# A change to a kernel

A Trainium2 kernel in raw Bass. Each change is traced through the code before it is run; then its result is given, and at the end why.

## The inputs

From the reference program:

~~~python
kernel_name = 'mk_adj_preln_d2_adj_r2_a82a8f'
~~~

The reference program's inputs, by name, type and shape:

~~~text
x: float32 [4096, 256]
adj: float32 [4096, 4096]
L0_gnn_ptr: int32 [33]
L0_gnn_Wq: float32 [256, 256]
L0_gnn_bq: float32 [256]
L0_gnn_Wk: float32 [256, 256]
L0_gnn_bk: float32 [256]
L0_gnn_Wv: float32 [256, 256]
L0_gnn_bv: float32 [256]
L1_gnn_W: float32 [256, 256]
~~~

## The kernel

This version passes the check below. Parts that the changes do not touch are left out, as marked.

~~~python
import math
import concourse.bass as bass
from concourse import mybir
from contextlib import ExitStack
from dataclasses import dataclass
F32 = mybir.dt.float32
BF16 = mybir.dt.bfloat16
F32R = mybir.dt.float32r
I32 = mybir.dt.int32
ALU = mybir.AluOpType
ACT = mybir.ActivationFunctionType
AX = mybir.AxisListType
P = 128
LN_EPS = 1e-5
FAR = -1.0e6
# ... lines 16 to 19 left out
PUSHED_OUT = 1.0e30
UPPER_BANK = (5, 0)
# ... lines 22 to 25 left out
class Step:
# ... lines 27 to 30 left out
    def plus(self, d):
        over = (self.par + d) // 2
        return Step(self.n + d, self.m + over, (self.par + d) % 2, (self.mp + over) % 2)
    def tile(self, half):
        return self.m + half * self.par
def step_at(n):
    return Step(n, n // 2, n % 2, (n // 2) % 2)
def graph_layers_kernel(nc, x, adj, ptr, Wq, bq, Wk, bk, Wv, bv, W, out):
    N, D = x.shape
    T = N // P
    HT = T // 2
    KD = D // P
    CH = 512
    BPC = CH // P
    NG = N // CH
    HALF = N // 2
    HC = HALF // CH
    NPTR = ptr.shape[0]
    QD = 4
    RB = P // QD
    QC = N // QD
    NQ = 4
    CC = QC // NQ
    KB = CC // RB
    PAIRS = HT // 2
    BATCH_END = (PAIRS // 2, PAIRS)
    XW = D + 2
    HALFWAY = HT // 2
    FIRST_CHUNKS = ([(t, q) for t in range(4) for q in range(2)] + [(t, q) for q in range(2, NQ) for t in range(2)]
                    + [(t, q) for t in range(2, 4) for q in range(2, NQ)])
    FIRST = len(FIRST_CHUNKS)
# ... lines 62 to 64 left out
    adj_t = adj.rearrange("(t p) n -> t p n", p=P)
# ... lines 66 to 68 left out
    with ctx:
        def sb(name, shape, dt=F32):
            return ctx.enter_context(nc.sbuf_tensor(name, shape, dt))
        def sem(name):
            return ctx.enter_context(nc.semaphore(name))
        x1_dram = nc.dram_tensor("x1_scratch", [N, XW], F32, kind="Internal").ap()
        x1_pairs = x1_dram.rearrange("(i j p) d -> i p j d", j=2, p=P)[:, :, :, 0:D]
        x1_halves = x1_dram.rearrange("(h s p) d -> s p h d", p=P, h=2)
# ... lines 77 to 104 left out
        tot = sb("tot", [P, 2])
        bn1 = sb("bn1", [P, 2, 6])
        mv1 = sb("mv1", [P, 2, 2])
# ... lines 108 to 116 left out
        size = sb("size", [P, 2, 2])
        norms_in = sb("norms_in", [P, T, 2])
# ... lines 119 to 125 stand in the diff
            return nc.alloc_sbuf_tensor_at(name, shape, dt, offset=region[where] + offset)
        values = place("values", [P, T, XW], "values")
        qx = place("qx", [P, T, XW], "qx")
        graph_row = place("graph_row", [P, N], "graph", dt=BF16)
        xin = place("xin", [P, 2, BPC, D], "adjL", N * 4)
# ... lines 131 to 137 stand in the diff
                words *= n
            first = next(small)
            for _ in range(-(-words // P) - 1):
                next(small)
# ... lines 142 to 160 stand in the diff
        q_lo = place("q_lo", [P, KD, P], "small", stage_at + KD * P * 4, F32R)
        keysU_hi = place("keysU_hi", [P, KD, HALF], "keys", 0, F32R)
        keysU_lo = place("keysU_lo", [P, KD, HALF], "keys", KD * HALF * 4, F32R)
# ... lines 164 to 168 left out
        adjL = place("adjL", [P, 2, N], "adjL")
        adjU = place("adjU", [P, N], "adjU")
# ... lines 171 to 174 left out
        product = place("product", [P, T, XW], "low")
        X_hi = place("X_hi", [P, T, XW], "qx", 0, F32R)
        X_lo = place("X_lo", [P, T, XW], "low", 0, F32R)
# ... lines 178 to 184 stand in the diff
        res = place("res", [P, T, XW], "adjU")
        x1_all = place("x1_all", [P, T, D], "keys")
# ... lines 187 to 189 left out
        BATCH_COLS = [(slice(None), slice(None), slice(first, end)) for first, end in
                      zip((0,) + BATCH_END, BATCH_END)]
        msq_slots = quarters(point_sq[:, 2])
        pair_sq = point_sq[:, 0:2].rearrange("p a (u m) -> p a u m", u=QD)
# ... lines 194 to 199 left out
        adjL_t = adjL[:, :, :].rearrange("p a (t c) -> p a t c", c=P)
# ... lines 201 to 206 left out
        bank = [bank0[:, :], bank12[:, 0:CH], bank12[:, CH:2 * CH], bank34[:, 0:CH], bank34[:, CH:2 * CH],
# ... lines 208 to 235 left out
        s_v = sem("values_copied")
        s_window = sem("adj_upper_window_in")
        s_beside = sem("adj_upper_rest_in")
        s_adjL = [sem("adj_lower_in0"), sem("adj_lower_in1")]
        s_xt = [sem("x_pair_in0"), sem("x_pair_in1")]
        s_x1_out = sem("x1_stored")
        s_q = sem("queries_staged")
        s_qk = sem("scores_in_psum")
        s_qk_used = sem("scores_read")
        s_seen = sem("waits_carried_for_reduces")
        s_sync_seen = sem("waits_carried_for_addresses")
# ... lines 247 to 252 left out
        s_expL = sem("lower_exp_done")
        s_pT_ps = sem("exp_turned")
        s_pT = sem("turned_exp_copied")
        s_pv = sem("group_of_values_summed")
# ... lines 257 to 263 stand in the diff
        s_pushed = sem("far_part_ready_and_block_pushed_out")
        s_early = sem("early_points_ready")
# ... lines 266 to 278 left out
        s_msq = sem("squares_of_pair_kept")
        s_scale = sem("scales_of_batch_ready")
        s_edge = sem("last_columns_ready")
        s_hi = sem("points_high_ready")
# ... lines 283 to 299 left out
        def wait(eng, s, value):
            if not isinstance(value, int) or value > 0:
                eng.wait_ge(s, value)
# ... lines 303 to 318 left out
        def is_step(s, value):
            n = s.n if isinstance(s, Step) else s
            return isinstance(n, int) and n == value
        def after(s, value):
            n = s.n if isinstance(s, Step) else s
            return not isinstance(n, int) or n > value
# ... lines 325 to 332 left out
        def _(sp):
# ... lines 334 to 350 left out
            def x_pair(s):
                wait(sp, s_x1, 2 * s.n - 2)
# ... lines 353 to 359 stand in the diff
                    norms_of(m, a, s_norms[1] if isinstance(m, int) and m >= BATCH_END[0] else s_norms[0])
            def norms_of(m, a, back):
                with nc.allow_non_contiguous_dma(reason="two words of each point"):
                    sp.dma_start(norms_slots[a * RB:(a + 1) * RB, :, m, :], x1_norms[a, m, :, :, D:D + 2])\
                      .then_inc(back, 16)
            def mean_adj(t, to, arrived):
                for a in (0, 2, 1, 3):
                    sp.dma_start(to[a * RB:(a + 1) * RB], adj_q[t, a]).then_inc(arrived, 16)
            sp.wait_ge(s_fast, 1)
            flag = sp.value_load(fast[0:1, 0:1], min_val=0, max_val=1)
            with sp.If(flag > 0):
                sp.dma_start(adjU[:, HALF:N], adj_t[HT][:, HALF:N]).then_inc(s_window, 16)
                sp.dma_start(adjU[:, 0:HALF], adj_t[HT][:, 0:HALF]).then_inc(s_beside, 16)
                sp.dma_start(adjL[:, 0], adj_t[0]).then_inc(s_adjL[0], 16)
                sp.wait_ge(s_v_ps, 2 * NG)
                def step(s):
                    nxt = s.plus(1)
# ... lines 377 to 396 stand in the diff
                mean_adj(1, first_adj[1], d_adj_1)
# ... lines 398 to 409 stand in the diff
                    x_pair(s)
                    for slot in range(2):
                        wait(sp, s_pT_ps, (2 * s.n + slot) * NG)
                        sp.dma_start(adjL[:, 0], adj_t[s.tile(HALFWAY) + HT * slot]).then_inc(g_adj, 16)
                    x1_store(s)
                steps(sp, pair)
                for m in range(PAIRS):
                    norms_back(m, HT)
                sp.wait_ge(s_mx, HT)
                for t, arrived in enumerate((d_adj[0], d_adj_1, d_adj[1], d_adj_3)):
                    mean_adj(t, first_adj[t], arrived)
            def mean_adj_next(t, par):
                sp.wait_ge(d_turned, place_of(t, NQ - 1) + 1)
# ... lines 423 to 443 left out
        def _(pool):
# ... lines 445 to 468 left out
            def points_whole(pieces):
                pool.wait_ge(s_scale, 1)
                for m, u in pieces:
                    t = u * PAIRS + m
                    always(pool)
                    pool.tensor_scalar(product[:, t, 0:D], product[:, t, 0:D], 0.0, v[8][:, t:t + 1], ALU.add, ALU.mult)
                    pool.drain()
                    pool.tensor_copy(X_hi[:, t, 0:D], product[:, t, 0:D])
# ... lines 477 to 493 stand in the diff
                    last = pool.tensor_tensor(res[:, t, 0:D], res[:, t, 0:D], x1_all[:, t, :], ALU.add)
                    if t % BPC == BPC - 1:
                        last.then_inc(s_out_first, 1)
            with pool.If(flag > 0):
                def stage_pair(s):
                    wait(pool, s_qk, (HC + 1) * s.n)
                    stage(s.tile(HALFWAY) + HT)
                    stage_low(s.tile(HALFWAY))
                def mask_lower(s):
                    low = s.tile(HALFWAY)
                    pool.wait_ge(s_adjL[s.par], turns(s))
                    always(pool)
# ... lines 506 to 518 stand in the diff
                    if is_step(s, HT - 2):
                        points_whole(EARLY_PIECES[:BEFORE_LAST])
# ... lines 521 to 535 left out
            with pool.Else():
                def pair(s):
                    for slot in range(2):
                        wait(pool, g_qk, NG * (2 * s.n + slot))
# ... lines 540 to 545 left out
        def _(pe):
# ... lines 547 to 559 left out
            def turn_h(g, par):
                pe.wait_ge(s_norm, g + 1)
                wait(pe, s_hT, KD * g)
# ... lines 563 to 574 left out
            def project(g, par):
                pe.wait_ge(s_hT, KD * (g + 1))
                for w in range(2):
                    for h in range(KD):
                        i = w * KD + h
                        wait(pe, s_kq, 4 * g + i - 3)
                        if i == 0:
                            wait(pe, s_grow, g)
# ... lines 583 to 622 left out
            def product(s, turned_so_far, b=7):
# ... lines 624 to 725 left out
            with pe.Else():
                pe.wait_ge(s_v, 2 * NG)
                def pair(s):
                    for slot in range(2):
# ... lines 730 to 744 left out
                        for c in range(NG):
# ... lines 746 to 751 left out
                            if c == 0:
                                wait(pe, s_x1, n - 1)
# ... lines 754 to 769 left out
        def _(act):
# ... lines 771 to 773 left out
            def relu_h(g, par):
                act.wait_ge(s_hT_ps, g + 1)
                wait(act, s_v_ps, 2 * g - 2)
                for k in range(KD):
                    act.activation(hT_hi[:, par, k, :], bank[k][:, :], ACT.Relu).then_inc(s_hT_hi, 1)
# ... lines 779 to 796 left out
            def project(g, par):
# ... lines 798 to 803 left out
                act.copy(graph_row[:, g * CH:(g + 1) * CH], bank[2][:, :]).then_inc(s_grow, 1)
            deviation(0)
            for n in range(3):
                act.wait_ge(s_wt_ps, n + 1)
                act.copy(wT_hi[:, n].rearrange("p k d -> p (k d)"), bank[2 + n][:, :]).then_inc(s_wt_hi, 1)
# ... lines 809 to 813 left out
            def cent_copy(s, b=7):
                act.wait_ge(s_cT_ps, s.n + 1)
                act.copy(centT[:, s.mp].rearrange("p k u (h a) c -> p h a (k u) c", a=2)[:, :, s.par],
                         bank[b][:, :].rearrange("p (h n c) -> p h n c", h=2, c=RB)).then_inc(s_cT, 1)
            def cent_squares(s):
                act.wait_ge(s_cent, 2 * s.n + 2)
# ... lines 820 to 826 stand in the diff
                kept = 2 + 2 * s.par
                act.wait_ge(s_mx_ps, s.n + 1)
                always(act)
                for slot in range(2):
                    act.activation(junk[:, 2 + slot], bank[b][:, slot * D:(slot + 1) * D], ACT.Square,
                                   accum_out=sq2[:, kept + slot:kept + slot + 1])
                act.copy(to[:, two, s.m, 0:D], bank[b][:, :].rearrange("p (h d) -> p h d", h=2)).then_inc(s_mx, 1)
                act.drain()
                act.copy(msq_slots[:, two, s.m], sq2[:, kept:kept + 2]).then_inc(s_msq, 1)
            done = [0]
# ... lines 837 to 848 stand in the diff
                act.activation(quarters(v[2][:, :])[c], quarters(v[3][:, :])[c], ACT.Ln, bias=ones[:, 0:1])
                act.activation(quarters(v[5][:, :])[c], quarters(v[3][:, :])[c], ACT.Ln, scale=-1.0,
                               bias=ones[:, 0:1]).then_inc(s_fa, 1)
            def point_tanh(batch):
                c = BATCH_COLS[batch]
                asked()
                act.activation(quarters(v[3][:, :])[c], quarters(v[3][:, :])[c], ACT.Tanh).then_inc(s_fa, 1)
            def adj_high(n, q=0):
                act.wait_ge(d_turned, n + 1)
                wait(act, d_mm, n - 3)
                act.copy(adjT_hi[n_slot(n, q)][:, :, :].rearrange("p k c -> p (k c)"), turned[n_slot(n, q)])\
                   .then_inc(d_hi, 1)
            act.wait_ge(s_fast, 1)
            flag = act.value_load(fast[0:1, 0:1], min_val=0, max_val=1)
            def mean_part():
# ... lines 864 to 869 left out
                def mean_out(t, par):
                    act.wait_ge(d_mm, place_of(t, NQ - 1) + 1)
                    bank_of_t = first_mean_bank[t] if isinstance(t, int) and t < 4 else mean_bank[par]
                    act.copy(res[:, t, :], bank_of_t[:, 0:XW]).then_inc(d_nom, 1)
                def mean_squares(t, odd, ready):
                    kept = 6 * odd
                    act.wait_ge(d_r, ready)
                    act.activation(junk[:, 0], res[:, t, 0:D], ACT.Square, scale=rec[:, bass.ds(t, 1)],
                                   accum_out=sq2[:, kept:kept + 1])
                    act.activation(res[:, t, 0:D], res[:, t, 0:D], ACT.Relu, scale=turn[:, bass.ds(t, 1)])
                    act.drain()
                    act.activation(junk[:, 1], res[:, t, 0:D], ACT.Square, accum_out=sq2[:, kept + 1:kept + 2])
                    act.drain()
# ... lines 883 to 895 stand in the diff
                for t in range(2):
# ... lines 897 to 921 left out
            with act.If(flag > 0):
                def exp_upper_rest(s):
                    act.wait_ge(s_maxU, s.n + 1)
                    act.activation(adjU[:, 0:HALF], adjU[:, 0:HALF], ACT.Exp, scale=2.0 * FAR,
                                   bias=neg_top[:, s.par, 1:2], accum_out=esum[:, s.par, 1, 0:1]).then_inc(s_expB, 1)
                def exp_upper(s):
                    act.activation(scores[:, s.par, :], scores[:, s.par, :], ACT.Exp, scale=2.0,
                                   bias=neg_top[:, s.par, 1:2], accum_out=esum[:, s.par, 1, 1:2]).then_inc(s_expU, 1)
                def exp_own(s):
                    act.wait_ge(s_maxL, s.n + 1)
                    act.activation(own[:, s.par, :], own[:, s.par, :], ACT.Exp, scale=2.0,
                                   bias=neg_top[:, s.par, 0:1], accum_out=esum[:, s.par, 0, 1:2]).then_inc(s_own, 1)
                def exp_lower(s):
                    act.activation(adjL[:, s.par], adjL[:, s.par], ACT.Exp, scale=2.0 * FAR,
                                   bias=neg_top[:, s.par, 0:1], accum_out=esum[:, s.par, 0, 0:1]).then_inc(s_expL, 1)
                def step(s):
                    last_step = is_step(s, HT - 1)
                    for c in range(HC + 1):
# ... lines 940 to 942 left out
                        elif c == 2 and after(s, 2):
# ... lines 944 to 950 stand in the diff
                        width = CH if c < HC else P
                        act.wait_ge(s_pT_ps, (HC + 1) * s.n + c + 1)
                        wait(act, s_pv, (HC + 1) * s.n + c - 1)
                        act.copy(probT[:, b].rearrange("p j c -> p (j c)")[:, 0:width], bank[3 + b][:, 0:width])\
                           .then_inc(s_pT, 1)
                        if c == 2 and not last_step:
# ... lines 957 to 967 stand in the diff
                        cent_copy(s.plus(-1))
                    if not last_step:
                        if after(s, 0):
                            cent_squares(s.plus(-1))
# ... lines 972 to 980 stand in the diff
                exp_lower(step_at(0))
# ... lines 982 to 995 stand in the diff
                    for slot in range(2):
                        n = 2 * s.n + slot
                        act.wait_ge(g_max, n + 1)
                        act.activation(adjL[:, 0, :], adjL[:, 0, :], ACT.Exp, scale=2.0, bias=neg_top[:, s.par, slot:slot + 1],
                                       accum_out=esum[:, s.par, slot, 0:1]).then_inc(g_exp, 1)
                        for c in range(NG):
                            act.wait_ge(s_pT_ps, NG * n + c + 1)
                            wait(act, s_pv, NG * n + c - 1)
# ... lines 1004 to 1011 left out
                act.drain()
# ... lines 1013 to 1024 stand in the diff
            def statistics(g, par):
# ... lines 1026 to 1040 left out
            def low_h(g, par):
                for k in range(KD):
                    dve.wait_ge(s_hT_hi, KD * g + k + 1)
                    dve.scalar_tensor_tensor(out=hT_lo[:, par, k, :], in0=bank[k][:, :], scalar=0.0,
                                             in1=hT_hi[:, par, k, :].bitcast(F32), op0=ALU.max,
# ... lines 1046 to 1052 stand in the diff
            dve.tensor_copy(row_no[:, :], row_no_i[:, :])
            dve.wait_ge(s_ident, 3)
# ... lines 1055 to 1089 left out
            def diagonal(g):
                wait(dve, s_grow_ps, g - 1)
# ... lines 1092 to 1096 left out
            def project(g, par):
# ... lines 1098 to 1102 left out
                if gu >= 0:
                    for h in range(KD):
                        dve.wait_ge(s_kq, 4 * g + KD + h + 1)
                        dve.scalar_tensor_tensor(out=keysU_lo[:, h, gu * CH:(gu + 1) * CH], in0=bank[2 + KD + h][:, :],
                                                 scalar=bqk[:, 1, h:h + 1],
                                                 in1=keysU_hi[:, h, gu * CH:(gu + 1) * CH].bitcast(F32),
                                                 op0=ALU.add, op1=ALU.subtract).then_inc(s_key_lo, 1)
                if g < NG - 1:
                    low_h(g + 1, 1 - par)
                for b in range(2):
                    dve.wait_ge(s_v_ps, 2 * g + b + 1)
                    dve.tensor_tensor(val_v[:, g, 2 * b:2 * b + 2, 0:D], bank[6 + b][:, :].rearrange("p (j d) -> p j d", j=2),
# ... lines 1115 to 1141 stand in the diff
                taken[0] += 1
                dve.wait_ge(s_fa, taken[0])
            def ts(o, a, s1, s2, op0, op1=ALU.bypass):
                last = dve.tensor_scalar(o, a, s1, s2, op0, op1) if s2 is not None else dve.tensor_scalar(o, a, s1, None, op0)
                return last
            def tt(o, a, b, op):
                return dve.tensor_tensor(o, a, b, op)
            def artanh_start(a, t1, t2):
# ... lines 1150 to 1154 left out
                tt(t1, t1, t2, ALU.mult).then_inc(s_f, 1)
# ... lines 1156 to 1174 left out
            Vh = [quarters(a[:, :]) for a in v]
            def points_norms(batch):
                c = BATCH_COLS[batch]
                v0, v3, v4 = (Vh[i][c] for i in (0, 3, 4))
                both, most = pair_sq[:, :, :, c[2]], pair_roots[:, :, :, c[2]]
                function_done()
                dve.reciprocal(v0, quarters(roots[:, 0])[c])
                dve.drain()
                tt(both, most, v0.unsqueeze(1).to_broadcast([P, 2, QD, BATCH_END[batch] - c[2].start]), ALU.mult)
                dve.drain()
# ... lines 1185 to 1204 stand in the diff
                dve.drain()
                tt(v1, most[:, 1], both[:, 0], ALU.mult)
# ... lines 1207 to 1243 stand in the diff
                c = BATCH_COLS[batch]
                v6, v7 = (Vh[i][c] for i in (6, 7))
                dve.drain()
                ts(v7, v6, 1e-15, -1.0, ALU.max, ALU.add)
                dve.drain()
                dve.tensor_copy(quarters(X_hi[:, :, D])[c], v7)
                dve.drain()
                tt(quarters(X_lo[:, :, D])[c], v7, quarters(X_hi[:, :, D])[c].bitcast(F32), ALU.subtract)\
                    .then_inc(s_edge, 1)
            def points_low(m):
                for u in range(QD):
                    t = u * PAIRS + m
                    dve.wait_ge(s_hi, (m - BATCH_END[0]) * QD + u + 1)
                    dve.scalar_tensor_tensor(out=X_lo[:, t, 0:D], in0=product[:, t, 0:D], scalar=v[8][:, t:t + 1],
                                             in1=X_hi[:, t, 0:D].bitcast(F32), op0=ALU.mult,
                                             op1=ALU.subtract).then_inc(s_lo, 1)
            def adj_turn(t, par, q, n):
                early = isinstance(t, int) and t < 4
                if q == 0 and early:
                    dve.wait_ge((d_adj[0], d_adj_1, d_adj[1], d_adj_3)[t], 16 * QD)
                elif q == 0:
                    dve.wait_ge(d_adj[par], 16 * QD * (t // 2) if isinstance(t, int) else 8 * QD * t - 8 * QD * par)
# ... lines 1266 to 1269 left out
            def adj_low(n, q=0):
                hi = adjT_hi[n_slot(n, q)][:, :, :].rearrange("p k c -> p (k c)").bitcast(F32)
                dve.wait_ge(d_hi, n + 1)
                dve.tensor_tensor(adjT_lo[n_slot(n, q)][:, :, :].rearrange("p k c -> p (k c)"), turned[n_slot(n, q)],
                                  hi, ALU.subtract).then_inc(d_lo, 1)
# ... lines 1275 to 1279 left out
            def mean_part():
                def finish_root(c):
                    ts(mean_sq[:, 0, c], mean_sq[:, 1, c], -1.0, 1.0, ALU.mult, ALU.add)
                    dve.drain()
                    ts(mean_sq[:, 0, c], mean_sq[:, 0, c], EPS, None, ALU.max).then_inc(s_f, 1)
# ... lines 1285 to 1302 left out
                def finish_scaled(c):
# ... lines 1304 to 1311 left out
                    ts(V[1][:, c], V[1][:, c], EPS, None, ALU.max).then_inc(s_f, 1)
# ... lines 1313 to 1326 left out
                def mean_scales(t, tiles, ready):
# ... lines 1328 to 1341 left out
                    tt(turn[:, cols], turn[:, cols], rec[:, cols], ALU.mult).then_inc(d_r, tiles)
# ... lines 1343 to 1366 left out
                adj_low(4)
                points_ratio(1)
# ... lines 1369 to 1375 stand in the diff
                points_low(4)
                adj_low(7)
# ... lines 1378 to 1399 left out
            with dve.If(flag > 0):
                def scores_upper(s, between=None):
# ... lines 1402 to 1409 stand in the diff
                                                 in0=adjU[:, HALF + c * CH:HALF + (c + 1) * CH],
                                                 in1=bank[1 + (s.par * (HC + 1) + c) % 2][:, :], scale=1.0,
                                                 scalar=-3.0e38, op0=ALU.add, op1=ALU.max,
                                                 accum_out=mx[:, c:c + 1]).then_inc(s_qk_used, 1)
                def scores_lower(s):
                    dve.drain()
                    dve.wait_ge(s_same, s.n + 1)
                    dve.wait_ge(s_qk, (HC + 1) * s.n + HC + 1)
# ... lines 1418 to 1430 left out
                def maximum_lower(s):
                    dve.wait_ge(s_adjL[s.par], turns(s))
                    dve.wait_ge(s_pushed, s.n + 1)
                    dve.drain()
                    wait(dve, s_pT_ps, (HC + 1) * (s.n - 1))
# ... lines 1436 to 1440 left out
                def sums(s):
                    dve.wait_ge(s_expL, s.n + 1)
                    dve.tensor_tensor(tot[:, :], esum[:, s.par, :, 0], esum[:, s.par, :, 1], ALU.add)
                    dve.drain()
# ... lines 1445 to 1461 stand in the diff
                        scores_lower(s.plus(1))
# ... lines 1463 to 1478 stand in the diff
                maximum_upper(step_at(0))
                maximum_lower(step_at(0))
# ... lines 1481 to 1492 stand in the diff
                    for slot in range(2):
                        n = 2 * s.n + slot
                        dve.wait_ge(g_adj, 16 * n + 16)
                        for c in range(NG):
# ... lines 1497 to 1502 left out
                            dve.tensor_tensor(near_c[:, :], mask_c[:, :], bank[1 + c % 2][:, :], ALU.mult).then_inc(g_qk_used, 1)
# ... lines 1504 to 1523 left out
                        attend(NG * n + NG, s, slot, 5 + slot)
                    centre(s)
# ... lines 1526 to 1532 stand in the diff
                adj_low(0)
# ... lines 1534 to 1554 left out
~~~

## The check

Each version is built for the chip and then run in the instruction-level simulator with its race detector on. The run must end, and the outputs must be finite and agree with the reference within bounds. A version can fail by a data race, a semaphore race, a deadlock, NaN or inf, wrong values, a read of memory that it has not written, or a refusal by the build. The simulator fills memory that was never written with NaN and refuses most reads of bytes that still belong to an earlier tile.

## Change 1, to the kernel above

~~~diff
--- before.py
+++ after.py
@@ -119,7 +119,7 @@
         region, at = {}, -(-nc.sbuf_base // 32) * 32
         for name, size_b in (("keys", 2 * KD * HALF * 4), ("low", HT * XW * 4), ("values", T * XW * 4), ("qx", T * XW * 4),
                              ("graph", N * 2), ("adjL", 2 * N * 4), ("scores", 2 * HALF * 4),
-                             ("adjU", N * 4), ("small", 55 * P * 4)):
+                             ("adjU", N * 4), ("small", 57 * P * 4)):
             region[name] = at
             at += -(-size_b // 32) * 32
         def place(name, shape, where, offset=0, dt=F32):
@@ -131,7 +131,7 @@
         w_raw = place("w_raw", [P, 3, KD, D], "scores")
         counts = place("counts", [P, T, NPTR], "adjU")
         border_eq = place("border_eq", [P, HT, NPTR], "adjL")
-        small = iter(range(0, 55 * P * 4, P * 4))
+        small = iter(range(0, 57 * P * 4, P * 4))
         def place_small(name, shape, dt=F32):
             words = 1
             for n in shape[1:]:
@@ -142,19 +142,17 @@
             return place(name, shape, "small", first, dt)
         probT = place_small("probT", [P, 2, BPC, P])
         xt = place_small("xt", [P, 2, 2, D])
-        x1 = place_small("x1", [P, 2, XW])
+        x1 = place_small("x1", [P, 2, 2, XW])
         cent = place_small("cent", [P, 2, D])
         centT_at = next(small)
-        small = iter(range(centT_at + 2 * KD * QD * P * 4, 55 * P * 4, P * 4))
+        small = iter(range(centT_at + 2 * KD * QD * P * 4, 57 * P * 4, P * 4))
         centT = place("centT", [P, 2, KD, QD, QD, RB], "small", centT_at)
         bv_row = place("bv_row", [P, 2, D], "small", centT_at)
         diag = place("diag", [P, 2, CH], "small", centT_at + 2 * D * 4, BF16)
         own = place_small("own", [P, 2, P])
         same = place_small("same", [P, 2, P])
-        factor = place_small("factor", [P, P])
         far_part = place_small("far_part", [P, P])
         near_part = place_small("near_part", [P, P])
-        pushed = place_small("pushed", [P, P])
         q_low = place_small("q_low", [P, KD, P])
         stage_at = next(small)
         q_hi = place("q_hi", [P, KD, P], "small", stage_at, F32R)
@@ -178,7 +176,7 @@
         adjT_hi = [place(f"adjT_hi{i}", [P, KB, P], "scores", i * KB * P * 4, F32R) for i in range(4)]
         adjT_lo = [place(f"adjT_lo{i}", [P, KB, P], "graph", i * KB * P * 4, F32R) for i in range(2)]
         adjT_lo += [place(f"adjT_lo{2 + i}", [P, KB, P], "values", HT * XW * 4 + i * KB * P * 4, F32R) for i in range(2)]
-        turned_1 = place("turned_1", [P, KB * P], "small", 47 * P * 4)
+        turned_1 = place("turned_1", [P, KB * P], "small", 49 * P * 4)
         turned_3 = place("turned_3", [P, KB * P], "values", HT * XW * 4 + 2 * KB * P * 4)
         adj_1 = place("adj_1", [P, QD, QC], "adjU")
         adj_3 = place("adj_3", [P, QD, QC], "keys")
@@ -257,7 +255,6 @@
         s_x1 = sem("x1_ready")
         s_cent = sem("centred_ready")
         s_csq = sem("centred_squared")
-        s_x1_last = [sem("x1_stored_before_last"), sem("x1_stored_last")]
         s_norms = [sem("norms_back0"), sem("norms_back1")]
         s_beside_norms = sem("norms_of_last_step_copied")
         s_same = sem("same_graph_ready")
@@ -353,7 +350,7 @@
                 sp.dma_start(xt[:, s.par], x_halves[s.tile(HALFWAY)]).then_inc(s_xt[s.par], 16)
             def x1_store(s):
                 sp.wait_ge(s_csq, s.n + 1)
-                sp.dma_start(x1_halves[s.tile(HALFWAY)], x1[:, :, :]).then_inc(s_x1_out, 16)
+                sp.dma_start(x1_halves[s.tile(HALFWAY)], x1[:, s.par]).then_inc(s_x1_out, 16)
             def norms_back(m, stored):
                 sp.wait_ge(s_x1_out, 16 * stored)
                 for a in range(QD):
@@ -377,20 +374,19 @@
                     if is_step(s, HT - 1):
                         sp.wait_ge(s_expL, HT - 1)
                         mean_adj(0, first_adj[0], d_adj[0])
-                    if not is_step(s, HT - 1):
+                    else:
+                        wait(sp, s_expL, s.n)
+                        sp.dma_start(adjL[:, nxt.par], adj_t[nxt.tile(HALFWAY)]).then_inc(s_adjL[nxt.par], 16)
                         sp.wait_ge(s_qk_used, (HC + 1) * s.n + HC)
                         sp.dma_start(adjU[:, HALF:N], adj_t[nxt.tile(HALFWAY) + HT][:, HALF:N]).then_inc(s_window, 16)
-                        wait(sp, s_expL, s.n)
-                        sp.dma_start(adjL[:, nxt.par], adj_t[nxt.tile(HALFWAY)]).then_inc(s_adjL[nxt.par], 16)
-                    if after(s, 1):
-                        x1_store(s.plus(-2))
-                    x_pair(s)
-                    if not is_step(s, HT - 1):
                         sp.wait_ge(s_expB, s.n + 1)
                         sp.sem_inc(s_sync_seen, 1)
                         sp.dma_start(adjU[:, 0:HALF], adj_t[nxt.tile(HALFWAY) + HT][:, 0:HALF]).then_inc(s_beside, 16)
-                    if s.par == 1 and after(s, 1) and not is_step(s, HT - 1):
-                        norms_back(s.plus(-3).m, s.n - 1)
+                    x_pair(s)
+                    if after(s, 1):
+                        x1_store(s.plus(-2))
+                    if s.par == 0 and after(s, 3):
+                        norms_back(s.plus(-4).m, s.n - 2)
                 steps(sp, step)
                 sp.wait_ge(s_expB, HT)
                 sp.wait_ge(s_qk_used, (HC + 1) * (HT - 1) + HC)
@@ -398,12 +394,11 @@
                 norms_back(PAIRS - 2, HT - 2)
                 sp.wait_ge(s_expL, HT)
                 mean_adj(2, first_adj[2], d_adj[1])
-                sp.wait_ge(s_x1_last[0], 16)
-                for a in range(0, QD, 2):
-                    norms_of(PAIRS - 1, a, s_norms[1])
                 sp.wait_ge(s_qk, (HC + 1) * HT)
                 mean_adj(3, first_adj[3], d_adj_3)
-                sp.wait_ge(s_x1_last[1], 16)
+                x1_store(step_at(HT - 2))
+                x1_store(step_at(HT - 1))
+                sp.wait_ge(s_x1_out, 16 * HT)
             with sp.Else():
                 sp.wait_ge(s_v_ps, 2 * NG)
                 def pair(s):
@@ -477,17 +472,9 @@
                     pool.drain()
                     pool.tensor_tensor(X_lo[:, t, 0:D], product[:, t, 0:D], X_hi[:, t, 0:D].bitcast(F32),
                                        ALU.subtract).then_inc(s_early, 1)
-            def points_high(m):
-                pool.wait_ge(s_scale, 2)
-                for u in range(QD):
-                    t = u * PAIRS + m
-                    pool.tensor_scalar(X_hi[:, t, 0:D], product[:, t, 0:D], 0.0, v[8][:, t:t + 1], ALU.add,
-                                       ALU.mult).then_inc(s_hi, 1)
             EARLY_PIECES = [(m, u) for m in range(BATCH_END[0]) for u in range(QD)]
             BEFORE_LAST = 6
             def mean_part():
-                for m in range(BATCH_END[0], PAIRS):
-                    points_high(m)
                 pool.wait_ge(s_x1_all, 16 * HT)
                 for t in range(FIRST_BATCH):
                     pool.wait_ge(d_scaled, t + 1)
@@ -506,13 +493,13 @@
                     pool.tensor_scalar(same[:, s.par, :], graph_t[:, low, :], graph_col[:, bass.ds(low, 1)], None,
                                        ALU.is_equal).then_inc(s_same, 1)
                     pool.drain()
-                    pool.tensor_scalar(factor[:, :], same[:, s.par, :], 1.0 - FAR, FAR, ALU.mult, ALU.add)
-                    pool.drain()
                     wait(pool, s_maxL, s.n)
                     always(pool)
-                    pool.tensor_tensor(far_part[:, :], adjL_t[:, s.par, low, :], factor[:, :], ALU.mult)
+                    pool.tensor_scalar(far_part[:, :], same[:, s.par, :], 1.0 - FAR, FAR, ALU.mult, ALU.add)
                     pool.drain()
-                    pool.tensor_copy(adjL_t[:, s.par, low, :], pushed[:, :]).then_inc(s_pushed, 1)
+                    pool.tensor_tensor(far_part[:, :], adjL_t[:, s.par, low, :], far_part[:, :], ALU.mult)
+                    pool.drain()
+                    pool.memset(adjL_t[:, s.par, low, :], PUSHED_OUT).then_inc(s_pushed, 1)
                 def step(s):
                     if not is_step(s, HT - 1):
                         stage_pair(s.plus(1))
@@ -820,7 +807,7 @@
                 always(act)
                 for slot in range(2):
                     last = act.activation(junk[:, slot], cent[:, slot], ACT.Square,
-                                          accum_out=x1[:, slot, D + 1:D + 2])
+                                          accum_out=x1[:, s.par, slot, D + 1:D + 2])
                 last.then_inc(s_csq, 1)
             def product_out(s, b=7, to=product_slots):
                 two = slice(2 * s.par, 2 * s.par + 2)
@@ -837,12 +824,18 @@
             def asked():
                 done[0] += 1
                 act.wait_ge(s_f, done[0])
-            def point_roots(batch):
+            def norm_roots(batch):
                 c = BATCH_COLS[batch]
-                act.wait_ge(s_msq, (2 * BATCH_END[batch]))
                 act.activation(quarters(roots[:, 0])[c], norms_slots[..., 0][c], ACT.Sqrt, bias=ln_eps[:, 0:1])
                 act.activation(quarters(roots[:, 1])[c], norms_slots[..., 1][c], ACT.Sqrt)
+            def product_roots(batch):
+                c = BATCH_COLS[batch]
+                act.wait_ge(s_msq, 2 * BATCH_END[batch])
                 act.activation(quarters(roots[:, 2])[c], msq_slots[c], ACT.Sqrt).then_inc(s_fa, 1)
+            def points_high(m):
+                for u in range(QD):
+                    t = u * PAIRS + m
+                    act.activation(X_hi[:, t, 0:D], product[:, t, 0:D], ACT.Copy, scale=v[8][:, t:t + 1]).then_inc(s_hi, 1)
             def point_logs(batch):
                 c = BATCH_COLS[batch]
                 asked()
@@ -883,13 +876,21 @@
                     act.copy(mean_sq[:, 1:3, t], sq2[:, kept:kept + 2])
                 def mean_scaled(t):
                     act.activation(res[:, t, 0:D], res[:, t, 0:D], ACT.Copy, scale=v[0][:, t:t + 1]).then_inc(d_scaled, 1)
-                point_roots(1)
+                product_roots(1)
                 adj_high(3)
                 point_logs(1)
                 adj_high(4)
                 adj_high(5)
                 point_tanh(1)
-                for n in range(6, FIRST):
+                adj_high(6)
+                act.wait_ge(s_scale, 2)
+                points_high(4)
+                adj_high(7)
+                points_high(5)
+                adj_high(8)
+                points_high(6)
+                points_high(7)
+                for n in range(9, FIRST):
                     adj_high(n)
                     if n > 12:
                         mean_out(n - 13, (n - 13) % 2)
@@ -944,7 +945,6 @@
                             product_out(s.plus(-3))
                         if c == 3 and last_step:
                             cent_squares(s.plus(-1))
-                            x1_store(s.plus(-1))
                         if c == 4 and last_step:
                             adj_high(0)
                         b = (s.par * (HC + 1) + c) % 2
@@ -957,11 +957,14 @@
                             exp_upper_rest(s.plus(1))
                         if c == 3 and not last_step:
                             exp_upper(s.plus(1))
-                    for n, function_of in enumerate((point_roots, point_logs, point_tanh)):
-                        if is_step(s, HT - 6 + n):
-                            if n == 0:
-                                act.wait_ge(s_norms[0], 16 * QD * BATCH_END[0])
-                            function_of(0)
+                    if is_step(s, HT - 6):
+                        act.wait_ge(s_norms[0], 16 * QD * BATCH_END[0])
+                        norm_roots(0)
+                        product_roots(0)
+                    if is_step(s, HT - 5):
+                        point_logs(0)
+                    if is_step(s, HT - 4):
+                        point_tanh(0)
                     if last_step:
                         product_out(s.plus(-3))
                     if after(s, 0):
@@ -972,9 +975,6 @@
                         if not is_step(s, HT - 2):
                             exp_own(s.plus(1))
                             exp_lower(s.plus(1))
-                def x1_store(s):
-                    act.wait_ge(s_csq, s.n + 1)
-                    act.dma_start(x1_halves[s.tile(HALFWAY)], x1[:, :, :]).then_inc(s_x1_last[s.par], 16)
                 exp_upper_rest(step_at(0))
                 exp_upper(step_at(0))
                 exp_own(step_at(0))
@@ -982,14 +982,14 @@
                 steps(act, step)
                 adj_high(1)
                 cent_squares(step_at(HT - 1))
-                x1_store(step_at(HT - 1))
                 cent_copy(step_at(HT - 1), 0)
                 adj_high(2)
                 product_out(step_at(HT - 3))
                 product_out(step_at(HT - 2), 6)
+                act.wait_ge(s_norms[1], 16 * QD * (PAIRS - 1 - BATCH_END[0]))
+                act.wait_ge(s_beside_norms, 2)
+                norm_roots(1)
                 product_out(step_at(HT - 1), 0)
-                act.wait_ge(s_norms[1], 16 * (QD * (PAIRS - BATCH_END[0]) - QD // 2))
-                act.wait_ge(s_beside_norms, 1)
                 mean_part()
             with act.Else():
                 def pair(s):
@@ -1013,12 +1013,14 @@
                 act.copy(product[:, :, 0:D], qx[:, :, 0:D]).then_inc(g_moved, 1)
                 done[0] = 0
                 act.wait_ge(s_norms[0], 16 * QD * BATCH_END[0])
-                point_roots(0)
+                norm_roots(0)
+                product_roots(0)
                 point_logs(0)
                 point_tanh(0)
                 for n in range(3):
                     adj_high(n)
                 act.wait_ge(s_norms[1], 16 * QD * (PAIRS - BATCH_END[0]))
+                norm_roots(1)
                 mean_part()
         @block.vector
         def _(dve):
@@ -1046,7 +1048,6 @@
                                              op1=ALU.subtract).then_inc(s_hT, 1)
             dve.memset(ln_eps[:, :], LN_EPS)
             dve.memset(ones[:, :], 1.0)
-            dve.memset(pushed[:, :], PUSHED_OUT)
             for i in range(HT):
                 dve.memset(borders[:, i:i + 1], float((i + 1) * P))
             dve.wait_ge(s_rows, 1)
@@ -1115,27 +1116,25 @@
                                       bv_row[:, :, :], ALU.add).then_inc(s_v, 1)
             for g in range(NG):
                 project(g, g % 2)
-            def attend(groups, s, slot, b, stored=None):
+            def attend(groups, s, slot, b):
                 dve.wait_ge(s_pv, groups)
                 dve.wait_ge(s_xt[s.par], turns(s))
-                wait(dve, s_x1_out, 16 * s.n if stored is None else 16 * stored)
-                if stored is not None:
-                    dve.wait_ge(s_x1_last[0], 16)
-                dve.scalar_tensor_tensor(out=x1[:, slot, 0:D], in0=bank[b][:, 0:D], scalar=tot[:, slot:slot + 1],
+                wait(dve, s_x1_out, 16 * s.n - 16)
+                dve.scalar_tensor_tensor(out=x1[:, s.par, slot, 0:D], in0=bank[b][:, 0:D], scalar=tot[:, slot:slot + 1],
                                          in1=xt[:, s.par, slot], op0=ALU.mult, op1=ALU.add).then_inc(s_x1, 1)
             def centre(s):
                 dve.drain()
                 for slot in range(2):
-                    dve.bn_stats(bn1[:, slot, :], x1[:, slot, 0:D])
+                    dve.bn_stats(bn1[:, slot, :], x1[:, s.par, slot, 0:D])
                 dve.drain()
                 for slot in range(2):
                     dve.bn_aggr(mv1[:, slot, :], bn1[:, slot, :])
                 dve.drain()
-                dve.tensor_copy(x1[:, :, D], mv1[:, :, 1])
+                dve.tensor_copy(x1[:, s.par, :, D], mv1[:, :, 1])
                 wait(dve, s_cT_ps, s.n)
                 wait(dve, s_csq, s.n)
                 for slot in range(2):
-                    dve.tensor_scalar(cent[:, slot], x1[:, slot, 0:D], mv1[:, slot, 0:1], 0.0, ALU.subtract, ALU.max)\
+                    dve.tensor_scalar(cent[:, slot], x1[:, s.par, slot, 0:D], mv1[:, slot, 0:1], 0.0, ALU.subtract, ALU.max)\
                        .then_inc(s_cent, 1)
             taken = [0]
             def function_done():
@@ -1185,20 +1184,24 @@
                 ts(v3, both[:, 0], EPS, CLIP, ALU.max, ALU.min).then_inc(s_f, 1)
                 ts(most, both, EPS, None, ALU.max)
                 dve.scalar_tensor_tensor(out=v4, in0=both[:, 1], scalar=EPS, in1=v0, op0=ALU.is_gt, op1=ALU.mult)
-            def points_series(batch):
+            def points_series(batch, first=True, last=True):
                 v3, v6, v7 = (Vh[i][BATCH_COLS[batch]] for i in (3, 6, 7))
                 dve.drain()
-                tt(v6, v3, v3, ALU.mult)
-                dve.drain()
-                ts(v7, v6, 1.0 / 13, None, ALU.mult)
-                for c in (11, 9, 7, 5, 3):
-                    dve.drain()
-                    dve.scalar_tensor_tensor(out=v7, in0=v7, scalar=1.0 / c, in1=v6, op0=ALU.add, op1=ALU.mult)
-                dve.drain()
-                dve.scalar_tensor_tensor(out=v7, in0=v7, scalar=1.0, in1=v3, op0=ALU.add, op1=ALU.mult)
+                if first:
+                    tt(v6, v3, v3, ALU.mult)
+                    dve.drain()
+                    ts(v7, v6, 1.0 / 13, None, ALU.mult)
+                    dve.drain()
+                    dve.scalar_tensor_tensor(out=v7, in0=v7, scalar=1.0 / 11, in1=v6, op0=ALU.add, op1=ALU.mult)
+                    dve.drain()
+                if last:
+                    for c in (9, 7, 5, 3):
+                        dve.scalar_tensor_tensor(out=v7, in0=v7, scalar=1.0 / c, in1=v6, op0=ALU.add, op1=ALU.mult)
+                        dve.drain()
+                    dve.scalar_tensor_tensor(out=v7, in0=v7, scalar=1.0, in1=v3, op0=ALU.add, op1=ALU.mult)
             def points_ratio(batch):
                 c = BATCH_COLS[batch]
-                v1, v3, v6, v7, v8 = (Vh[i][c] for i in (1, 3, 6, 7, 8))
+                v1, v3, v6, v8 = (Vh[i][c] for i in (1, 3, 6, 8))
                 both, most = pair_sq[:, :, :, c[2]], pair_roots[:, :, :, c[2]]
                 dve.drain()
                 dve.reciprocal(both, most)
@@ -1207,37 +1210,41 @@
                 dve.drain()
                 dve.scalar_tensor_tensor(out=v8, in0=v3, scalar=TINY_ARG, in1=v1, op0=ALU.is_lt, op1=ALU.mult)
                 dve.scalar_tensor_tensor(out=v6, in0=v3, scalar=TINY_ARG, in1=v1, op0=ALU.is_ge, op1=ALU.mult)
+            def points_argument(batch):
+                v2, v3, v5, v6, v7, v8 = (Vh[i][BATCH_COLS[batch]] for i in (2, 3, 5, 6, 7, 8))
                 dve.drain()
                 tt(v7, v7, v8, ALU.mult)
-            def points_argument(batch):
-                v2, v3, v5, v6, v7 = (Vh[i][BATCH_COLS[batch]] for i in (2, 3, 5, 6, 7))
-                dve.drain()
                 function_done()
                 tt(v2, v2, v5, ALU.subtract)
                 dve.drain()
                 dve.scalar_tensor_tensor(out=v2, in0=v2, scalar=0.5, in1=v6, op0=ALU.mult, op1=ALU.mult)
                 dve.drain()
                 tt(v3, v2, v7, ALU.add).then_inc(s_f, 1)
-            def points_factor(batch):
+            def points_kept(batch):
                 c = BATCH_COLS[batch]
-                v0, v3, v4, v5, v6, v8 = (Vh[i][c] for i in (0, 3, 4, 5, 6, 8))
-                both = pair_sq[:, :, :, c[2]]
-                dve.drain()
-                tt(v4, v4, both[:, 1], ALU.mult)
+                v4, v5 = (Vh[i][c] for i in (4, 5))
+                dve.drain()
+                tt(v4, v4, pair_sq[:, 1, :, c[2]], ALU.mult)
                 dve.drain()
                 tt(v5, v4, v4, ALU.mult)
                 dve.drain()
                 dve.scalar_tensor_tensor(out=v5, in0=v5, scalar=-0.5, in1=msq_slots[c], op0=ALU.mult, op1=ALU.mult)
+            def points_length(batch):
+                v0, v3, v4, v6 = (Vh[i][BATCH_COLS[batch]] for i in (0, 3, 4, 6))
                 dve.drain()
                 function_done()
                 tt(v6, v3, v3, ALU.mult)
                 tt(v0, v3, v4, ALU.mult)
+            def points_conformal(batch):
+                v5, v6 = (Vh[i][BATCH_COLS[batch]] for i in (5, 6))
                 dve.drain()
                 tt(v6, v6, v5, ALU.mult)
                 dve.drain()
                 ts(v6, v6, 0.5, None, ALU.add)
                 dve.drain()
                 dve.reciprocal(v6, v6)
+            def points_scale(batch):
+                v0, v6, v8 = (Vh[i][BATCH_COLS[batch]] for i in (0, 6, 8))
                 dve.drain()
                 dve.scalar_tensor_tensor(out=v8, in0=v6, scalar=1e-15, in1=v0, op0=ALU.max, op1=ALU.mult).then_inc(s_scale, 1)
             def points_edge(batch):
@@ -1369,7 +1376,10 @@
                 points_argument(1)
                 adj_low(5)
                 first_turn(6)
-                points_factor(1)
+                points_kept(1)
+                points_length(1)
+                points_conformal(1)
+                points_scale(1)
                 adj_low(6)
                 points_edge(1)
                 first_turn(7)
@@ -1402,8 +1412,8 @@
                     dve.wait_ge(s_window, 16 * s.n + 16)
                     wait(dve, s_pT_ps, (HC + 1) * (s.n - 2) + HC)
                     for c in range(HC):
-                        if c == 2 and between is not None:
-                            between()
+                        if c >= 2 and between is not None:
+                            between(c)
                         dve.wait_ge(s_qk, (HC + 1) * s.n + c + 1)
                         dve.sem_inc(s_seen, 1)
                         dve.tensor_tensor_reduce(out=scores[:, s.par, c * CH:(c + 1) * CH],
@@ -1445,17 +1455,32 @@
                     dve.reciprocal(tot[:, :], tot[:, :])
                     dve.drain()
                 def tiles_out(s):
-                    stored = HT - 2 if is_step(s, HT - 1) else None
-                    attend((HC + 1) * s.n + HC, s, 1, UPPER_BANK[s.par], stored)
-                    attend((HC + 1) * s.n + HC + 1, s, 0, 6, stored)
+                    attend((HC + 1) * s.n + HC, s, 1, UPPER_BANK[s.par])
+                    attend((HC + 1) * s.n + HC + 1, s, 0, 6)
                     centre(s)
-                def early_points(s, parts, first):
-                    for n, part in enumerate(parts):
-                        if is_step(s, first + n):
-                            part(0)
+                def early_points(s, c):
+                    if is_step(s, HT - 5) and c == 2:
+                        points_norms(0)
+                    if is_step(s, HT - 5) and c == 3:
+                        points_series(0, last=False)
+                    if is_step(s, HT - 4) and c == 2:
+                        points_series(0, first=False)
+                    if is_step(s, HT - 4) and c == 3:
+                        points_ratio(0)
+                    if is_step(s, HT - 4) and c == HC:
+                        points_argument(0)
+                    if is_step(s, HT - 3) and c == 2:
+                        points_kept(0)
+                        points_length(0)
+                    if is_step(s, HT - 3) and c == 3:
+                        points_conformal(0)
+                    if is_step(s, HT - 3) and c == HC:
+                        points_scale(0)
+                    if is_step(s, HT - 2) and c == 2:
+                        points_edge(0)
                 def step(s):
                     if not is_step(s, HT - 1):
-                        scores_upper(s.plus(1), lambda: early_points(s, (points_norms, points_ratio), HT - 5))
+                        scores_upper(s.plus(1), lambda c: early_points(s, c))
                     if after(s, 0):
                         sums(s.plus(-1))
                     if not is_step(s, HT - 1):
@@ -1463,16 +1488,16 @@
                         maximum_upper(s.plus(1))
                     if after(s, 0):
                         tiles_out(s.plus(-1))
-                    early_points(s, (points_series, points_argument, points_factor, points_edge), HT - 5)
+                    early_points(s, HC)
                     if not is_step(s, HT - 1):
                         maximum_lower(s.plus(1))
-                def norms_beside():
-                    dve.wait_ge(s_csq, HT)
+                def norms_beside(s):
+                    dve.wait_ge(s_csq, s.n + 1)
                     for slot in range(2):
-                        a = 2 * slot + 1
+                        a = 2 * slot + s.par
                         for u in range(QD):
                             last = dve.tensor_copy(norms_slots[a * RB:(a + 1) * RB, u, PAIRS - 1, :],
-                                                   x1[u * RB:(u + 1) * RB, slot, D:D + 2])
+                                                   x1[u * RB:(u + 1) * RB, s.par, slot, D:D + 2])
                     last.then_inc(s_beside_norms, 1)
                 scores_upper(step_at(0))
                 scores_lower(step_at(0))
@@ -1481,12 +1506,13 @@
                 steps(dve, step)
                 first_turn(0)
                 first_turn(1)
+                norms_beside(step_at(HT - 2))
                 adj_low(0)
                 sums(step_at(HT - 1))
                 tiles_out(step_at(HT - 1))
                 first_turn(2)
                 adj_low(1)
-                norms_beside()
+                norms_beside(step_at(HT - 1))
                 mean_part()
             with dve.Else():
                 def pair(s):
@@ -1526,7 +1552,8 @@
                 steps(dve, pair)
                 dve.wait_ge(g_moved, 1)
                 taken[0] = 0
-                for part in (points_norms, points_series, points_ratio, points_argument, points_factor, points_edge):
+                for part in (points_norms, points_series, points_ratio, points_argument, points_kept, points_length,
+                             points_conformal, points_scale, points_edge):
                     part(0)
                 first_turn(0)
                 first_turn(1)
~~~

### Trace

1. Hunks in order.
- `small` grows from 55 to 57 units; `x1` becomes [P, 2, 2, XW], one half per parity; `factor` and `pushed` go; `turned_1` moves from 47 to 49.
- Semaphores `s_x1_last[0/1]` go.
- SP: `x1_store` sends `x1[:, s.par]`, always on `s_x1_out`; the adjL load, adjU window, `x_pair`, store and `norms_back` are reordered; the last two stores move from ACT to SP.
- Pool: `points_high` leaves; `far_part` also holds the factor; a memset replaces the copy of `pushed`.
- ACT: `point_roots` splits into `norm_roots` and `product_roots`; `points_high` arrives; the two tail stores leave.
- DVE: `attend` waits for `16 * s.n - 16`; the `points_*` parts split and move into `between(c)`; `norms_beside` runs twice.
- The other branch calls the split functions.

2. Sizes. `points_high(4)` to `(7)` fit PAIRS = 8, so HT = 16, N = 4096 and T = 32. With D = 256, XW is 258. The old `x1` had 516 words, or 5 units of 128. The new one has 1032 words, or 9 units. Four more units less `factor` and `pushed` makes +2, so 55 becomes 57. `turned_1` shifts by the same two units. The space grows by 1024 bytes per partition. The total cannot be formed because `nc.sbuf_base` depends on left-out allocations.

3. Pool mask. `far_part` is written after `wait(pool, s_maxL, s.n)`, as it was before. A drain follows the factor and another follows the product. The in-place product reads and writes the same elements. The memset fills an fp32 SBUF block with the constant that `pushed` held and increments `s_pushed` itself. Values and waits are kept; no other printed line names either removed buffer.

4. Early points, batch 0. ACT does roots at step 10, logs at 11 and tanh at 12. DVE does norms and half the series at 11; the remaining series, ratio and argument at 12; kept, length and conformal at 13. Does the split series damage v6? `points_ratio` overwrites v6 at c == 3 of step 12, while the last series part read it at c == 2 and a drain stands between. The reciprocal chain has c = 11 in the first part and 9, 7, 5, 3 in the second, so all terms remain. `v7 * v8` moves to `points_argument` behind a drain. The third `function_done` now stands at c == 2 of DVE step 13. It needs the tanh of ACT step 12, which comes before that step's `cent_squares`. The exponentials there need maxima that DVE produced in step 12. No printed cycle appears; the PE order is left out.

5. Batch 1. `product_roots(1)`, logs and tanh give three `s_fa` increments for three `function_done` calls. ACT waits `s_scale` 2 after `adj_high(6)`. DVE runs `first_turn(6)` before `points_kept(1)` and increments `s_scale` in `points_scale(1)` before `points_low(4)`. ACT then gives `s_hi` in the order m = 4..7, u = 0..3, which `points_low` expects. The ACT operand is an SBUF tile with a per-partition scale, and the output is `X_hi` in F32R. The PE's needs between `adj_high` calls are left out.

6. Norms. `norms_back` runs at n = 4, 6, ..., 14 for m = 0..5, and m = 6 follows the loop. Batch 0 is complete with 16 DMAs, and ACT at step 10 asks for 16*4*4 = 256. `s_norms[1]` receives m = 4, 5, 6, or 12 DMAs, and ACT asks for 192. Pair m = 7 comes from `norms_beside(14)` with a = 0, 2 and `norms_beside(15)` with a = 1, 3. All four quarters are written, and `s_beside_norms` reaches 2. These final counts close.

7. x1 reuse. Step n writes half n % 2, which store n-2 reads. `attend(n)` waits for 16(n-1), the total of stores 0..n-2. For n = 2 it wants 16 (store 0); for n = 8 it wants 112 (stores 0..6); for n = 15 it wants 224 (stores 0..13). The totals are right. Can a later store be in flight when the wait is met?

8. At n = 8, store 7 is issued by SP step 9 after `sp.wait_ge(s_csq, 8)`. That needs `centre(7)`, done in DVE step 8. `attend(8)` stands in DVE step 9. Before store 7, SP step 9 waits for `s_expL` 9, `s_qk_used` and `s_expB` 10. The latter rests on `maximum_upper(9)`, run in DVE step 8. None of these needs `attend(8)`, so store 7 can be issued before its wait is met.

9. Is store 6 then certain to have landed before store 7 starts? `attend(7)` waited only for 96, meaning stores 0..5. SP step 8 issued store 6 and then ran `norms_back(2, 6)`, asking for 96 and not 112. SP has no other printed wait on `s_x1_out` before store 7. Therefore stores 6 and 7 can both be outstanding on one counter.

10. Does their shared SP queue order completions? The Trainium skill, in its DMA page, says completion is not FIFO per issuing engine. It says that two DMAs in flight sharing a semaphore can satisfy a cumulative wait before the earlier one has landed, because up to 16 engines increment independently.

11. What closed this before? The single `x1` with a wait for `16 * s.n` meant that `attend(n)` saw all earlier stores complete before store n could be issued. Only one store was outstanding on `s_x1_out`, and the ACT stores had their own counters. The pair loads, which can overlap, use `s_xt[s.par]`. The new double buffer has no such split.

12. `norms_back` has the fault. At SP step 4, stores 0..2 are issued, then it waits for 32 to mean stores 0 and 1. Store 2 was issued just before, and no printed wait proves store 1 complete. Increments of store 2 can fill the count while store 1's DRAM rows are read. The old line asked for `s.n - 1` after the same number of stores had been issued.

13. The other branch has the same `attend` formula and per-pair stores. After the loops, `16 * HT` waits for everything, so the final x1 reload is sound. The last two stores have no circular need: `attend(15)` asks for store 13, issued in SP step 15.

14. Weighing: totals, values, slots and the traced function waits hold. The fault is the cumulative wait on `s_x1_out` with two stores outstanding, at the first `norms_back`. The x1 or DRAM data race is its consequence; the ambiguous increments come first. The forecast is a semaphore race, with some doubt over whether the detector treats one queue's completions as ordered.

Verdict before the run: it fails with a semaphore race (chance of passing: 24 in 100).

### Result

The version failed with a semaphore race.

~~~text
SemaphoreRace: SP (I-211) waits for semaphore $132 x1_stored >= 32, which can be met by SP (I-193) (incremented it to 32) and also by SP (I-209) (incremented it to 48): on hardware the wait may pass after either.
~~~

## Trying a fix

Step 12 found this: SP's `x1_stored >= 32` is the first `norms_back` wait, at step 4. I-193 is likely store 1 (to 32) and I-209 store 2 (to 48). A repair must count the halves apart.

~~~diff
--- before.py
+++ after.py
@@ -237,5 +237,5 @@
         s_adjL = [sem("adj_lower_in0"), sem("adj_lower_in1")]
         s_xt = [sem("x_pair_in0"), sem("x_pair_in1")]
-        s_x1_out = sem("x1_stored")
+        s_x1_out = [sem("x1_stored0"), sem("x1_stored1")]
         s_q = sem("queries_staged")
         s_qk = sem("scores_in_psum")
@@ -351,7 +351,8 @@
             def x1_store(s):
                 sp.wait_ge(s_csq, s.n + 1)
-                sp.dma_start(x1_halves[s.tile(HALFWAY)], x1[:, s.par]).then_inc(s_x1_out, 16)
+                sp.dma_start(x1_halves[s.tile(HALFWAY)], x1[:, s.par]).then_inc(s_x1_out[s.par], 16)
             def norms_back(m, stored):
-                sp.wait_ge(s_x1_out, 16 * stored)
+                for half_out in s_x1_out:
+                    sp.wait_ge(half_out, 8 * stored)
                 for a in range(QD):
                     norms_of(m, a, s_norms[1] if isinstance(m, int) and m >= BATCH_END[0] else s_norms[0])
@@ -399,5 +400,6 @@
                 x1_store(step_at(HT - 2))
                 x1_store(step_at(HT - 1))
-                sp.wait_ge(s_x1_out, 16 * HT)
+                for half_out in s_x1_out:
+                    sp.wait_ge(half_out, 8 * HT)
             with sp.Else():
                 sp.wait_ge(s_v_ps, 2 * NG)
@@ -1120,5 +1122,5 @@
                 dve.wait_ge(s_pv, groups)
                 dve.wait_ge(s_xt[s.par], turns(s))
-                wait(dve, s_x1_out, 16 * s.n - 16)
+                wait(dve, s_x1_out[s.par], 16 * s.m)
                 dve.scalar_tensor_tensor(out=x1[:, s.par, slot, 0:D], in0=bank[b][:, 0:D], scalar=tot[:, slot:slot + 1],
                                          in1=xt[:, s.par, slot], op0=ALU.mult, op1=ALU.add).then_inc(s_x1, 1)
~~~

Store n follows `attend(n)`, which now waits for store n-2 on the same counter, so each counter has one store outstanding. Every `stored` is even, so `8 * stored` per counter keeps the totals. At step 4 store 2 is ordered after store 0 landed. One semaphore is added where two went. Risks are a left-out use of `s_x1_out` and a second fault that the first one hid; passing is likelier than not. Chance of passing: 76 in 100.

The patched version passed the check.

The run confirms counters per half in this check; it was not made on a chip. The patch cures the fault: two stores may still be outstanding, but on different counters, and it gives up nothing of the change. "A repair must count the halves apart" is too strong: waiting for each store before issuing the next would also serve, at the cost of the overlap. The `attend` hunk was not tested alone.

## Why change 1 failed

The deciding rule is the Trainium skill's DMA page: a DMA's 16 increments come from engines that finish independently, and two DMAs in flight on one semaphore can fill a count early.

Before the change `attend` waited for `16 * s.n`, so at most one store was outstanding on that counter, and `norms_back` asked for all the stores issued on it. A chip could now read norm words of pair 0 before store 1 lands (not run).

The trace in hindsight. Step 12 describes the reported wait itself. Recounted: 96 + 10 + 6 = 112, 16 * 14 = 224, 256 and 192 norm increments, 5 to 9 units for `x1`.

The result settles the doubt in step 14 for this wait: the checker does not take the increments of these two stores, issued on one queue, as ordered. No message names the `attend` waits of steps 8 to 10. In the patched version store 2 may still be in flight at step 4's wait for 16 on its half; that is safe, because store 2 is issued only after `attend(2)` has seen store 0 complete.

Steps 2, 4 and 5 left the space total and the PE order open, on left-out lines; the patched version keeps those lines and passes.

To carry over. When a buffer is doubled and a reuse wait is relaxed by one transfer, count how many DMAs can be outstanding on each semaphore at every wait on it, including waits on other engines; where an uncounted one is ordered neither after the wait nor after the counted ones, a semaphore per buffer half closes the gap, provided that each transfer of a half is issued only after the half's previous one has been seen complete.
